# A change to a kernel

A Trainium2 kernel in Tile. Each change is traced through the code before it is run; then its result is given, and at the end why.

## The inputs

From the reference program:

~~~python
kernel_name = 'mk_gps_d2_gnn_r16_2b2e33'
~~~

The reference program's inputs, by name, type and shape:

~~~text
x: float32 [3125, 256]
src: int32 [100000]
dst: int32 [100000]
edge_attr_64: float32 [100000, 64]
L0_gnn_Wq: float32 [256, 256]
L0_gnn_Wk: float32 [256, 256]
L0_gnn_Wv: float32 [256, 256]
L0_gnn_W1: float32 [64, 256]
L0_gnn_b1: float32 [256]
L0_gnn_W2: float32 [256, 8]
L0_gnn_b2: float32 [8]
L0_gnn_Wo: float32 [256, 256]
L0_gnn_bo: float32 [256]
L0_mix_w_qkv: float32 [256, 768]
L0_mix_b_qkv: float32 [768]
L0_mix_kln_g: float32 [32]
L0_mix_kln_b: float32 [32]
L0_mix_vln_g: float32 [32]
L0_mix_vln_b: float32 [32]
L0_mix_w1: float32 [256, 256]
L0_mix_b1: float32 [256]
L0_mix_w2: float32 [256, 256]
L0_mix_b2: float32 [256]
L0_ffn_gate_w: float32 [256, 8]
L0_ffn_gate_b: float32 [8]
L0_ffn_w1: float32 [8, 256, 1024]
L0_ffn_b1: float32 [8, 1024]
L0_ffn_w2: float32 [8, 1024, 256]
L0_ffn_b2: float32 [8, 256]
L1_gnn_W1: float32 [256, 256]
L1_gnn_W2: float32 [256, 256]
L1_gnn_b: float32 [256]
L1_mix_Wqkv: float32 [768, 256]
L1_mix_ln1_g: float32 [256]
L1_mix_ln1_b: float32 [256]
L1_mix_W1: float32 [256, 256]
L1_mix_b1: float32 [256]
L1_mix_W2: float32 [256, 256]
L1_mix_b2: float32 [256]
L1_mix_ln2_g: float32 [256]
L1_mix_ln2_b: float32 [256]
L1_ffn_attention_mask: float32 [8, 1, 1, 256]
L1_ffn_wr: float32 [256, 1]
L1_ffn_br: float32 [1]
L1_ffn_w1: float32 [256, 1024]
L1_ffn_b1: float32 [1024]
L1_ffn_w2: float32 [1024, 256]
L1_ffn_b2: float32 [256]
~~~

## The kernel

This version passes the check below. Parts that the changes do not touch are left out, as marked.

~~~python
import math
from contextlib import ExitStack
from itertools import zip_longest
import concourse.bass as bass
import concourse.tile as tile
from concourse import mybir
from concourse._compat import with_exitstack
F32 = mybir.dt.float32
BF16 = mybir.dt.bfloat16
I32 = mybir.dt.int32
AF = mybir.ActivationFunctionType
ALU = mybir.AluOpType
AX = mybir.AxisListType
PSUM = bass.MemoryType.PSUM
N, E, D, H, FE = 3125, 100000, 256, 8, 64
HD = D // H
P, T = 125, 25
ET = E // P
G = 8
# ... lines 20 to 23 left out
SKIP = 1.0e6
# ... lines 25 to 27 left out
NE, FF = 8, 1024
CAP = math.ceil(1.25 * N / NE)
DG = D + NE
KSEL = N // 2 - 1
NG, NR, KB = 40, 4, 5
GT = NR * KB
RUN = KB * P
# ... lines 35 to 44 left out
def indirect(idx):
    return bass.IndirectOffsetOnAxis(ap=idx, axis=0)
class Rows:
# ... lines 48 to 50 left out
    def __getitem__(self, at):
        p, t, d = at
        if isinstance(t, slice):
            assert t.start // 10 == (t.stop - 1) // 10
            return self.tiles[t.start // 10][p, slice(t.start % 10, t.start % 10 + t.stop - t.start), d]
# ... lines 56 to 62 left out
def kernel_body(ctx: ExitStack, tc: tile.TileContext, a, out):
# ... lines 64 to 70 left out
    moe_in = dram("moe_in", (NE * CAP, D + 2))
# ... lines 72 to 85 left out
    def evac(o, i, scale=1.0):
# ... lines 87 to 89 left out
        else:
            nc.scalar.activation(o, i, AF.Copy, scale=scale)
# ... lines 92 to 95 left out
    jp = const.tile([128, 128], I32, name="jp")
# ... lines 97 to 120 left out
    for h in range(4):
        s = slice(h * HD, (h + 1) * HD)
# ... lines 123 to 128 left out
    trip = keep.tile([1, 1], I32, name="trip")
    flag = keep.tile([1, 1], I32, name="flag")
    def move(engine, dst, src):
        for r in (slice(0, P // 16 * 16), slice(P // 16 * 16, P)):
# ... lines 133 to 221 left out
    WHOLE = [x1.tile([128, KB, 2 * D + H + 1], F32, name=f"KV{i}") for i in range(3)]
# ... lines 223 to 226 left out
    all_srcs = edges.tile([128, NG * GT], I32, name="srcs")
    nc.gpsimd.memset(all_srcs[96:], 0)
    srcs = all_srcs[:P]
    dl = edges.tile([P, NG * GT], F32, name="dl")
# ... lines 231 to 244 left out
    with tc.tile_pool(name="a1", bufs=1) as a1, tc.tile_pool(name="a2", bufs=2) as a2, \
            tc.tile_pool(name="a3", bufs=1) as a3, tc.tile_pool(name="a4", bufs=2) as a4, \
            tc.tile_pool(name="pa", bufs=1, space=PSUM) as pa:
# ... lines 248 to 261 left out
        for g in range(0, T, 5):
            xn = a2.tile([P, 5, D], F32, name="xn")
            mv, rs = layernorm(a2, xn, X[:, g:g + 5, :], "ln0")
            nc.scalar.activation(mean0[:, g:g + 5], mv[:, :, 0], AF.Copy)
            nc.vector.reciprocal(std[:, g:g + 5], rs)
            nc.scalar.activation(std[:, g:g + 5], std[:, g:g + 5], AF.Copy, bias=1.0)
            for i in range(5):
                nc.gpsimd.tensor_add(X[:, g + i, :], X[:, g + i, :], xn[:, i, :])
            transpose_tokens(pa, xT[:, :, g:g + 5, :], xn)
# ... lines 271 to 274 left out
        def tables():
            with tc.tile_pool(name="c0", bufs=1) as c0:
                RP, RA = NG * NR // 2, 2 * KB
                flat = "(p j) -> p j"
                sr = c0.tile([RP, 2 * RUN], I32, name="sr")
                nc.sync.dma_start(sr, a["src"].rearrange(flat, p=RP))
                dr = c0.tile([RP, 2 * RUN], I32, name="dr")
                nc.sync.dma_start(dr, a["dst"].rearrange(flat, p=RP))
                with tc.tile_pool(name="c1", bufs=1) as c1:
                    nxt = c1.tile([RP, 2 * RUN], I32, name="nxt")
# ... lines 285 to 312 left out
                    nc.scalar.activation(db, df.rearrange("p a e -> p (a e)"), AF.Copy)
                    yield
                    nc.scalar.dma_start(dl_tab.rearrange(flat, p=RP), db)
                    for o, i in ((srcs, sf), (dl, df.rearrange("p a (k e) -> p (a k) e", e=P))):
                        o = o.rearrange("p (q a) -> p q a", a=RA)
                        for a0 in range(0, RA, KB):
                            ps = pa.tile([128, 512], F32, name="prep", bufs=2)[:P, :KB * RP].rearrange("p (k q) -> p k q", k=KB)
                            for k in range(KB):
                                nc.tensor.transpose(ps[:, k, :], i[:, a0 + k, :], ident[:RP, :RP])
                                yield
                            nc.vector.tensor_copy(o[:, :, a0:a0 + KB], ps.rearrange("p k q -> p q k"))
# ... lines 324 to 351 left out
                    for c in range(NR):
                        s = slice(c * W, (c + 1) * W)
# ... lines 354 to 373 left out
                with tc.tile_pool(name="c2", bufs=1) as c2:
# ... lines 375 to 382 left out
                    qi = c2.tile(whole, I32, name="eqi")
# ... lines 384 to 398 left out
                    nc.scalar.activation(rec[:, :, 0], q, AF.Copy)
# ... lines 400 to 414 left out
                    nc.vector.memset(none, -SKIP)
# ... lines 416 to 425 left out
                    for k0 in range(0, NCW, 128):
# ... lines 427 to 435 left out
                        at = c2.tile([128, 1], I32, name="found_i", bufs=2)
# ... lines 437 to 439 left out
                        nc.gpsimd.indirect_dma_start(out=we[:nk].rearrange("p e c -> p (e c)"), out_offset=None, in_=flat_tab,
                                                     in_offset=indirect(at[:nk, 0:1]))
# ... lines 442 to 487 left out
        for t in range(T):
# ... lines 489 to 499 left out
            nc.scalar.activation(q, ps[:P, :D], AF.Copy, scale=1.0 / math.sqrt(HD))
            q3 = a2.tile([P, 3, D], BF16, name="q3", bufs=3)
            for i in range(3):
                nc.scalar.activation(q3[:, i, :], q, AF.Copy)
# ... lines 504 to 509 left out
        for x in (nc.gpsimd.memset(zero[:, :D + 1], 0.0), nc.gpsimd.memset(zero[:, D + 1:], SKIP)):
# ... lines 511 to 514 left out
        nc.gpsimd.dma_start(moe_in[:whole].rearrange("(p k) d -> p k d", p=128),
                            row(zero, [128, whole // 128, D + 2]))
        nc.gpsimd.dma_start(moe_in[whole:], zero[:NE * CAP - whole, :])
# ... lines 518 to 618 left out
    def onehot(pool, g):
        oh = pool.tile([P, GT, W], F32, name="oh")
        nc.vector.tensor_tensor(oh, col(dl[:, g * GT:(g + 1) * GT], [P, GT, W]), row(iota[:P, :W], [P, GT, W]),
                                ALU.is_equal)
        return oh
    def rows_at(pool, firsts, n, after):
        k = firsts.shape[1]
        at = pool.tile([1, k], I32, name=f"at{k}", bufs=4)
# ... lines 627 to 632 left out
    def to_window(pool, psum, seg, g, n, then=lambda i: i):
        u = pool.tile([128, n], F32, name="u")
        nc.scalar.activation(u, seg, AF.Copy)
# ... lines 636 to 640 left out
    with tc.tile_pool(name="l1", bufs=1) as l1, tc.tile_pool(name="l2", bufs=2) as l2, \
            tc.tile_pool(name="pl", bufs=1, space=PSUM) as pl:
# ... lines 643 to 653 left out
        WHOLE = WHOLE + [l1.tile([128, KB, 2 * D + H + 1], F32, name=f"KV{i}") for i in range(3, NKV)]
# ... lines 655 to 669 left out
        before = [None]
# ... lines 671 to 675 left out
        def load_features(g):
            for r in (slice(0, PF // 16 * 16), slice(PF // 16 * 16, PF)):
                nc.sync.dma_start(EF[g % 2][r, :FJ, :].rearrange("p j f -> p (j f)"), efv[r, g, :])
        def turn_features(g):
            efT = efTs[g] = l2.tile([128, PF, F2], F32, name="efT")
            for i0 in range(0, F2, 4):
                ni = min(4, F2 - i0)
                tps = pl.tile([128, 4, 128], F32, name="tr", bufs=2)
# ... lines 684 to 687 left out
                nc.scalar.activation(efT[:, :, i0:i0 + ni], tps[:, :ni, :PF].rearrange("f i p -> f p i"), AF.Copy)
        def hidden(g, k):
# ... lines 690 to 692 left out
            ps = pl.tile([128, 2, 512], F32, name="hidden")
            for s in range(2):
                f = slice(s * FE, (s + 1) * FE)
# ... lines 696 to 700 left out
        def score(g, b):
            i0, ni = SC[b]
            q = P // FJ
            sps = pl.tile([128, 3, P], F32, name="score")
            for c in range(2):
                for r in range(NR):
                    p0 = (r * KB + i0) * q
# ... lines 708 to 711 left out
        def turn_scores(g, b):
            i0, ni = SC[b]
            if b == 0:
                biases[g] = l2.tile([P, NR, KB, H], F32, name="bias")
            tps = pl.tile([128, 4, 128], F32, name="tr", bufs=2)
            for i in range(ni):
                pe(nc.tensor.transpose(tps[:P, i, :], scts[g, b][:, i, :], ident))
            nc.scalar.activation(biases[g][:, :, i0:i0 + ni, :].rearrange("p r i h -> p i r h"),
                                 tps[:P, :ni, :].rearrange("p i (r w) -> p i r w", w=W)[:, :, :, :H], AF.Copy)
        iotas = {}
        for part, n in (("hi", 2 * -(-HI // 2)), ("lo", LO)):
            iotas[part] = l1.tile([P, n], BF16, name="iota_" + part)
            nc.gpsimd.iota(iotas[part], pattern=[[1, n]], base=0, channel_multiplier=0, allow_small_or_imprecise_dtypes=True)
        bank = pl.tile([128, 512], F32, name="seg")
        seg, count = bank[:, :D + H + 1], bank[:HI, 384:384 + LO]
        def digits(g):
            ohs = []
            for part, op, by in (("hi", ALU.logical_shift_right, 6), ("lo", ALU.bitwise_and, LO - 1)):
                digit = l2.tile([P, GT], I32, name="digit")
                nc.vector.tensor_single_scalar(digit, srcs[:, g * GT:(g + 1) * GT], by, op=op)
                twice = l2.tile([P, GT, 2], BF16, name="twice")
                nc.vector.tensor_copy(twice, col(digit, [P, GT, 2]))
                ohs.append(l2.tile([P, GT, iotas[part].shape[1]], BF16, name="oh_" + part, bufs=1))
                one_hots(ohs[-1], iotas[part], twice)
# ... lines 736 to 738 left out
        def counts(ohs):
            for i in range(GT):
                pe(nc.tensor.matmul(count, ohs[0][:, i, :HI], ohs[1][:, i, :], start=i == 0, stop=i == GT - 1))
            nc.vector.tensor_add(deg, deg, count)
        outs = {}
        def turn_output(g):
            o = outs[g]
            tps = pl.tile([128, 2, 256], F32, name="tr", bufs=2)
# ... lines 747 to 749 left out
            nc.scalar.activation(outs[g], tps[:, :, :WG], AF.Copy)
        def project(g):
            oT = outs.pop(g)
            ps = pl.tile([128, 512], F32, name="tr", bufs=2)
# ... lines 754 to 756 left out
            nc.scalar.activation(ow[:, :DG], ps[:, :DG], AF.Copy)
            at = rows_at(l2, first[:1, g * NR:g * NR + 1], WG, ow[:1, :1])[0]
            nc.sync.dma_start(o_tab[at, :], ow[:, :D])
            nc.sync.dma_start(og_tab[at, :], ow[:, D:])
        ows = {}
        top = l1.tile([128, H], F32, name="top0")
        nc.vector.memset(top, NEG)
        last = None
        nkv = 0
        tops = []
        load_features(0)
        load_features(1)
        turn_features(0)
        for k in range(6):
            hidden(0, k)
        for b in range(2):
            score(0, b)
            turn_scores(0, b)
        turn_features(1)
        for g in range(NG):
            more = g + 1 < NG
            if g + 2 < NG:
                load_features(g + 2)
            oh = onehot(l2, g)
            dlb, q3 = DLB[g % 2], Q3[g % 2]
            at = rows_at(l2, first[:1, g * NR:(g + 1) * NR], W, tops[g - 2][:1, :1] if g > 1 else None)
            for k in range(NR):
                i, rows = k // 2, slice(k % 2 * WQ, k % 2 * WQ + W)
                nc.sync.dma_start(dlb[rows, i, :], rows_of(dl_tab[(g * NR + k) * RUN:(g * NR + k + 1) * RUN], W))
                nc.sync.dma_start(q3[rows, i].rearrange("p k d -> p (k d)"), q_tab[at[k], :])
            ohT = l2.tile([128, 2, RUN], BF16, name="ohT")
            nc.vector.tensor_scalar(ohT, dlb, nthq, None, op0=ALU.is_equal)
            ohs = digits(g)
            sc = l2.tile([P, GT, H], F32, name="sc")
            kvs = []
            for z in range(2):
                pair = []
                for r in range(2 * z, 2 * z + 2):
                    kv, whole = KV[nkv % NKV], WHOLE[nkv % NKV]
                    nkv += 1
                    pair.append(kv)
                    for i in range(KB):
                        e = g * GT + r * KB + i
                        nc.gpsimd.indirect_dma_start(out=whole[:, i, :2 * D], out_offset=None, in_=kv_tab,
                                                     in_offset=indirect(all_srcs[:, e:e + 1]))
                kvs += pair
                for u, i0 in enumerate(range(0, KB, 2)):
                    nt = min(2, KB - i0)
                    pss = [pl.tile([P, 2, D], F32, name="qe", bufs=2) for _ in pair]
                    for i in range(nt):
                        for k in range(3):
                            for r, ps in enumerate(pss):
                                w = slice(r * WQ, (r + 1) * WQ)
                                pe(nc.tensor.matmul(ps[:, i, :], ohT[w, z, (i0 + i) * P:(i0 + i + 1) * P], q3[w, z, k, :],
                                                    start=k == 0, stop=k == 2))
                    for kv, ps in zip(pair, pss):
                        nc.vector.tensor_mul(kv[:, i0:i0 + nt, :D], kv[:, i0:i0 + nt, :D], ps[:, :nt, :])
                    if more:
                        hidden(g + 1, 3 * z + u)
                if g:
                    (project if z else turn_output)(g - 1)
                if not more and z:
                    for i in range(0, T, 5):
                        move(nc.sync, X[:, i:i + 5, :], xrows[:, i:i + 5, :])
                for r, kv in enumerate(pair):
                    r0 = (2 * z + r) * KB
                    nc.vector.tensor_reduce(sc[:, r0:r0 + KB, :], kv[:, :, :D].rearrange("p g (h d) -> p g h d", d=HD),
                                            AX.X, ALU.add)
            nc.vector.tensor_add(sc, sc, biases[g].rearrange("p r i h -> p (r i) h"))
            mp = l2.tile([P, H], F32, name="mp")
            nc.vector.tensor_reduce(mp, sc.rearrange("p j h -> p h j"), AX.X, ALU.max)
            if more:
                score(g + 1, 0)
            counts(ohs)
            tps = pl.tile([128, 512], F32, name="tr", bufs=2)
            pe(nc.tensor.transpose(tps[:H, :P], mp, ident[:P, :P]))
            mh = l2.tile([H, 1], F32, name="mh")
            nc.vector.tensor_reduce(mh, tps[:H, :P], AX.X, ALU.max)
            if more:
                score(g + 1, 1)
            tps = pl.tile([128, 512], F32, name="tr", bufs=2)
            pe(nc.tensor.matmul(tps[:, :H], mh.to_broadcast([H, 128]), ident[:H, :H], start=True, stop=True))
            old, top = top, l2.tile([128, H], F32, name="top", bufs=4)
# ... lines 840 to 855 stand in the diff
                                            start=i == 0, stop=i == KB - 1))
            if g:
                cps = pl.tile([128, 512], F32, name="tr", bufs=2)
                pe(nc.tensor.matmul(cps[:1, :D + H + 1], sel[:, g - 1:g], last, start=True, stop=True))
                f = l2.tile([1, H], F32, name="f")
                nc.vector.tensor_sub(f, old[:1], top[:1])
                nc.scalar.activation(f, f, AF.Exp)
                car = l2.tile([1, D + H + 1], F32, name="car")
                nc.vector.tensor_tensor(car[:, :D].rearrange("p (h d) -> p h d", d=HD),
                                        cps[:1, :D].rearrange("p (h d) -> p h d", d=HD), col(f, [1, H, HD]), ALU.mult)
                nc.vector.tensor_mul(car[:, D:D + H], cps[:1, D:D + H], f)
                nc.vector.tensor_copy(car[:, D + H:], cps[:1, D + H:D + H + 1])
            if more:
                turn_scores(g + 1, 0)
                turn_scores(g + 1, 1)
            U = l2.tile([WG, D + H + 1], F32, name="U")
            nc.scalar.activation(U, to_window(l2, pl, seg, g, D + H + 1, pe), AF.Copy)
            if g + 2 < NG:
                turn_features(g + 2)
            if g:
                nc.vector.tensor_add(U[:1, :], U[:1, :], car)
            last = U
            den = U[:, D:D + H]
            low = l2.tile([WG, H], F32, name="low")
            nc.vector.tensor_scalar(low, den, LOWEST, U[:, D + H:], op0=ALU.is_lt, op1=ALU.mult)
            nc.vector.tensor_max(gap, gap, low)
            rd = l2.tile([WG, H], F32, name="rd")
            nc.vector.tensor_scalar_max(rd, den, TINY)
            nc.vector.reciprocal(rd, rd)
            o = outs[g] = l2.tile([WG, D], F32, name="o")
            nc.vector.tensor_tensor(o.rearrange("p (h d) -> p h d", d=HD),
                                    U[:, :D].rearrange("p (h d) -> p h d", d=HD), col(rd, [WG, H, HD]), ALU.mult)
            ows[g] = l2.tile([WG, DG + 1], F32, name="ow")
            nc.vector.tensor_scalar(ows[g][:, DG:], U[:, D + H:], 0.0, None, op0=ALU.is_gt)
        turn_output(NG - 1)
        project(NG - 1)
        nc.sync.dma_start(node_tab[2].rearrange("(p j) -> p j", j=LO), deg)
        nc.sync.dma_start(outdeg, node_tab[2, :N].rearrange("(p t) -> p t", t=T))
        many = l1.tile([HI, 1], F32, name="many")
        nc.vector.tensor_reduce(many, deg, AX.X, ALU.max)
        nc.vector.tensor_scalar(many, many, 256.0, None, op0=ALU.is_gt)
        nc.vector.tensor_max(bad[:HI], bad[:HI], many)
        wide = l1.tile([128, 1], F32, name="wide")
        nc.vector.tensor_reduce(wide, gap, AX.X, ALU.max)
        nc.vector.tensor_max(bad, bad, wide)
        tps = pl.tile([128, 512], F32, name="tr", bufs=2)
        nc.tensor.transpose(tps[:1, :128], bad, ident)
        worst = l1.tile([1, 1], F32, name="worst")
        nc.vector.tensor_reduce(worst, tps[:1, :128], AX.X, ALU.max)
        nc.vector.tensor_scalar(flag, worst, 0.0, None, op0=ALU.is_gt)
    def block_indices(pool, step):
        v = pool.tile([P, T], F32, name="v")
        nc.vector.tensor_scalar(v, nblk, step, None, op0=ALU.is_gt)
        b = pool.tile([P, T], F32, name="b")
        nc.vector.tensor_scalar(b, bstart, step, float(NBLK - 1), op0=ALU.add, op1=ALU.subtract)
        nc.vector.tensor_mul(b, b, v)
        bi = pool.tile([P, T], I32, name="bi")
        nc.vector.tensor_scalar_add(bi, b, float(NBLK - 1))
        return bi
    with tc.If(nc.values_load(flag[0:1, 0:1], min_val=0, max_val=1)):
        with tc.tile_pool(name="qp", bufs=1) as qp:
            Q = qp.tile([P, T, D], F32, name="Q")
            with tc.tile_pool(name="q3p", bufs=1) as q3p:
                qq = q3p.tile([P, T, 3, D], BF16, name="qq")
                nc.sync.dma_start(qq.rearrange("p t i d -> p t (i d)"),
                                  q_tab[:N].rearrange("(p t) c -> p t c", t=T))
                nc.vector.tensor_add(Q, qq[:, :, 0, :], qq[:, :, 1, :])
                nc.vector.tensor_add(Q, Q, qq[:, :, 2, :])
            with tc.tile_pool(name="ed", bufs=1) as ed:
                dsti = ed.tile([P, ET], I32, name="dsti")
                nc.sync.dma_start(dsti, a["dst"].rearrange("(p j) -> p j", j=ET))
                srci = ed.tile([P, ET], I32, name="srci")
                nc.sync.dma_start(srci, a["src"].rearrange("(p j) -> p j", j=ET))
                fill = ed.tile([128, 100, ROW], F32, name="fill")
                nc.gpsimd.memset(fill[:, :, :H], NEG)
                nc.gpsimd.memset(fill[:, :, H:], SKIP)
                nc.scalar.dma_start(rec_tab.rearrange("(p a r) c -> p a (r c)", p=128, r=100),
                                    fill.rearrange("p r c -> p (r c)")[:, None, :].to_broadcast([128, 10, 100 * ROW]))
                digit = ed.tile([P, ET], I32, name="digit")
                digits = {}
                for name, eids in (("d", dsti),):
                    for part, op, by in (("hi", ALU.logical_shift_right, 6), ("lo", ALU.bitwise_and, LO - 1)):
                        nc.vector.tensor_single_scalar(digit, eids, by, op=op)
                        f = ed.tile([P, ET], F32, name=name + part)
                        nc.vector.tensor_copy(f, digit)
                        digits[name + part] = f
# ... lines 942 to 954 left out
                with tc.tile_pool(name="b1", bufs=1) as b1, tc.tile_pool(name="b2", bufs=2) as b2, \
                        tc.tile_pool(name="pb", bufs=1, space=PSUM) as pb:
# ... lines 957 to 967 left out
                    nb_i = b1.tile([HI, LO], I32, name="nb_i")
# ... lines 969 to 995 left out
                    nbi2 = b1.tile([P, T], I32, name="nbi2")
# ... lines 997 to 1000 left out
                with tc.tile_pool(name="e1", bufs=1) as e1, tc.tile_pool(name="e2", bufs=2) as e2, \
                        tc.tile_pool(name="e3", bufs=3) as e3, tc.tile_pool(name="pe", bufs=1, space=PSUM) as pe:
# ... lines 1003 to 1012 left out
                    for j in range(0, ET, G):
# ... lines 1014 to 1028 left out
                        nc.scalar.activation(hiT, ops[:, :, :P], AF.Copy)
# ... lines 1030 to 1049 left out
                        place = e2.tile([P, G], I32, name="place")
# ... lines 1051 to 1056 left out
                        nc.scalar.activation(efT, tps, AF.Copy)
# ... lines 1058 to 1064 left out
                        sps = pe.tile([P, G, H], F32, name="score")
# ... lines 1066 to 1070 left out
                        for i in range(G):
                            s = nc.gpsimd.indirect_dma_start(out=rec_tab, out_offset=indirect(place[:, i:i + 1]),
                                                             in_=rec[:, i, :], in_offset=None)
                            tc.declare_no_dep(s.ins, group="places", reason="each edge has its own place")
                            tc.add_to_no_dep_group("places", s.ins)
            with tc.tile_pool(name="y1", bufs=1) as l1, tc.tile_pool(name="y2", bufs=2) as l2, \
                    tc.tile_pool(name="y3", bufs=3) as l3, tc.tile_pool(name="py", bufs=2, space=PSUM) as pl:
                acc = l1.tile([P, T, D], F32, name="acc")
                nc.gpsimd.memset(acc, 0.0)
                den = l1.tile([P, T, H], F32, name="den")
                nc.vector.memset(den, 0.0)
                mx = l1.tile([P, T, H], F32, name="mx")
                nc.vector.memset(mx, NEG)
                step = l1.tile([P, 1], F32, name="step")
                nc.vector.memset(step, 0.0)
                NB = 3
                KV = [l1.tile([P, G, 2 * D], F32, name=f"KV{i}") for i in range(NB)]
                for t in KV:
                    nc.vector.memset(t, 0.0)
                n = nc.values_load(trip, min_val=0, max_val=E)
                with tc.For_i(0, n, 1):
                    bi = block_indices(l2, step)
                    nc.vector.tensor_scalar_add(step, step, 1.0)
                    for t in range(T):
                        rec = l3.tile([P, G, ROW], F32, name="rec")
                        nc.gpsimd.indirect_dma_start(out=rec.rearrange("p g c -> p (g c)"), out_offset=None, in_=blk_tab,
                                                     in_offset=indirect(bi[:, t:t + 1]))
                        si = l3.tile([P, G], I32, name="si")
                        nc.vector.tensor_copy(si, rec[:, :, H])
                        kv = KV[t % NB]
                        for s in range(G):
                            nc.gpsimd.indirect_dma_start(out=kv[:, s, :], out_offset=None, in_=kv_tab,
                                                         in_offset=indirect(si[:, s:s + 1]), bounds_check=N - 1,
                                                         oob_is_err=False)
                        prod = l2.tile([P, G, D], F32, name="prod")
                        nc.vector.tensor_mul(prod, kv[:, :, :D], row(Q[:, t, :], [P, G, D]))
                        sc = l2.tile([P, G, H], F32, name="sc")
                        nc.vector.tensor_reduce(sc.rearrange("p g h -> p (g h)"),
                                                prod.rearrange("p g (h d) -> p (g h) d", d=HD), AX.X, ALU.add)
                        nc.vector.tensor_add(sc, sc, rec[:, :, :H])
                        m = l2.tile([P, H], F32, name="m")
                        nc.vector.tensor_reduce(m, sc.rearrange("p g h -> p h g"), AX.X, ALU.max)
                        nc.vector.tensor_max(m, m, mx[:, t, :])
                        old = l2.tile([P, H], F32, name="old")
                        nc.vector.tensor_sub(old, mx[:, t, :], m)
                        nc.scalar.activation(old, old, AF.Exp)
                        nc.vector.tensor_copy(mx[:, t, :], m)
                        nc.vector.tensor_sub(sc, sc, row(m, [P, G, H]))
                        ex = l2.tile([P, G, H], F32, name="ex")
                        nc.scalar.activation(ex, sc, AF.Exp)
                        es = l2.tile([P, H], F32, name="es")
                        nc.vector.tensor_reduce(es, ex.rearrange("p g h -> p h g"), AX.X, ALU.add)
                        nc.vector.tensor_mul(den[:, t, :], den[:, t, :], old)
                        nc.vector.tensor_add(den[:, t, :], den[:, t, :], es)
                        wv = l2.tile([P, G, D], F32, name="prod")
                        nc.vector.tensor_tensor(wv.rearrange("p g (h d) -> p g h d", d=HD),
                                                kv[:, :, D:].rearrange("p g (h d) -> p g h d", d=HD),
                                                ex[:, :, :, None].to_broadcast([P, G, H, HD]), ALU.mult)
                        ps = pl.tile([P, D], F32, name="ps")
                        mm(ps, [(ident[:P, :P], wv[:, s, :]) for s in range(G)])
                        at = acc[:, t, :].rearrange("p (h d) -> p h d", d=HD)
                        nc.vector.tensor_mul(at, at, col(old, [P, H, HD]))
                        nc.vector.tensor_add(acc[:, t, :], acc[:, t, :], ps)
                nc.vector.tensor_scalar_max(den, den, TINY)
                nc.vector.reciprocal(den, den)
                nc.vector.tensor_mul(den, den, col(hasin, [P, T, H]))
                orows, ogrows = (tab[:N].rearrange("(p t) c -> p t c", t=T) for tab in (o_tab, og_tab))
                for t in range(T):
                    o = l2.tile([P, D], F32, name="o")
                    nc.vector.tensor_tensor(o.rearrange("p (h d) -> p h d", d=HD),
                                            acc[:, t, :].rearrange("p (h d) -> p h d", d=HD),
                                            col(den[:, t, :], [P, H, HD]), ALU.mult)
                    oT = l2.tile([128, 2, P], F32, name="oT")
                    transpose_one(pl, oT, o)
                    ps = pl.tile([P, DG], F32, name="pw")
                    mm(ps, [(oT[:, k, :], wo[:, k, :]) for k in range(2)])
                    o = l2.tile([P, DG + 1], F32, name="ow")
                    nc.vector.tensor_copy(o[:, :DG], ps)
                    nc.vector.tensor_copy(o[:, DG:], hasin[:, t:t + 1])
                    nc.sync.dma_start(orows[:, t, :], o[:, :D])
# ... lines 1151 to 1157 stand in the diff
    win_rows = win_tab.rearrange("p (c j o) -> p c j o", c=2, o=2)
    values = g1.tile([128, T * CW], BF16, name="values")
    nc.gpsimd.iota(values, pattern=[[1, T * CW]], base=0, channel_multiplier=0,
                   allow_small_or_imprecise_dtypes=True)
    def build(b, adj, pool, psum, pe=lambda x: x, bufs=4):
        k0, k1 = b * CB // CW, min((b + 1) * CB // CW, NCW)
        ends_of = pool.tile([128, 2, CB // CW * CT, 2], BF16, name="ends_of")
        nc.sync.dma_start(ends_of[:, :, :(k1 - k0) * CT, :], win_rows[:, :, k0 * CT:k1 * CT, :])
        for k in range(k0, k1, 2):
            op = pool.tile([128, 2 * CT, P + 1], BF16, name="op", bufs=bufs)
            oc = pool.tile([128, 2 * CT, T * CW], BF16, name="oc", bufs=bufs)
            for c, oh in enumerate((op, oc)):
                one_hots(oh, values[:, :oh.shape[2]], ends_of[:, c, (k - k0) * CT:(k - k0 + 2) * CT, :])
            ps = psum.tile([P, 2, T * CW], F32, name="build", bufs=bufs)
            for j in range(2 * CT):
                pe(nc.tensor.matmul(ps[:, j // CT, :], op[:, j, :P], oc[:, j, :], start=j % CT == 0,
                                    stop=j % CT == CT - 1))
            at = (k * CW) % CB
            nc.scalar.activation(adj[:, :, at:at + 2 * CW].rearrange("p t (k d) -> p k t d", d=CW),
                                 ps.rearrange("p k (t d) -> p k t d", d=CW), AF.Copy)
            yield
    with_adj = ctx.enter_context(ExitStack())
    odd = with_adj.enter_context(tc.tile_pool(name="adj", bufs=1)).tile([P, T, CB], BF16, name="adj1")
    with tc.tile_pool(name="f1", bufs=1) as f1, tc.tile_pool(name="f2", bufs=2) as f2, \
            tc.tile_pool(name="pf", bufs=2, space=PSUM) as pf:
        orows, ogrows = (tab[:N].rearrange("(p t) c -> p t c", t=T) for tab in (o_tab, og_tab))
        for i, g in enumerate(range(0, T, 5)):
            move(nc.scalar if i % 2 else nc.sync, xn[:, g:g + 5, :], orows[:, g:g + 5, :])
        lgo = f1.tile([P, T, NE + 1], F32, name="lgo")
        nc.scalar.dma_start(lgo, ogrows)
        gbias = load_row(f1, a["L0_ffn_gate_b"], "gbias")
        b1 = load(f1, a["L0_ffn_b1"], [128, NE, 8], "fb1")
        b2 = f1.tile([128, NE, D], F32, name="fb2")
        nc.sync.dma_start(b2.rearrange("p e d -> p (e d)"), rows_of(a["L0_ffn_b2"], 128))
        wts = {}
        def load_expert(e):
            w1 = f2.tile([128, 2, FF], F32, name="w1")
            nc.sync.dma_start(w1, a["L0_ffn_w1"][e].rearrange("(c p) n -> p c n", p=128))
            w2 = f2.tile([128, 8, D], F32, name="w2")
            nc.sync.dma_start(w2, a["L0_ffn_w2"][e].rearrange("(c p) n -> p c n", p=128))
            wts[e] = w1, w2
        load_expert(0)
        load_expert(1)
        for g in range(0, T, 5):
            nc.vector.tensor_add(X[:, g:g + 5, :], X[:, g:g + 5, :], xn[:, g:g + 5, :])
        nc.scalar.activation(hasin, lgo[:, :, NE], AF.Copy)
        mv, rs = layernorm(f1, xn, X, "ln1", scalar=True)
        lg = f1.tile([P, T, NE], F32, name="lg")
        nc.vector.tensor_add(lgx, lgx, lgo[:, :, :NE])
        shift = f1.tile([P, T], F32, name="shift")
        nc.vector.tensor_sub(shift, mv[:, :, 0], mean0)
        nc.vector.tensor_tensor(lg, col(shift, [P, T, NE]), row(gsum, [P, T, NE]), ALU.mult)
        nc.vector.tensor_sub(lg, lgx, lg)
        nc.vector.tensor_mul(lg, lg, col(rs, [P, T, NE]))
        nc.vector.tensor_add(lg, lg, row(gbias, [P, T, NE]))
        S3 = [P, T, NE]
        r1 = f1.tile([P, T], F32, name="r1")
        nc.vector.tensor_reduce(r1, lg, AX.X, ALU.max)
        nc.vector.tensor_sub(lg, lg, col(r1, S3))
        nc.scalar.activation(lg, lg, AF.Exp)
        nc.vector.tensor_reduce(r1, lg, AX.X, ALU.add)
        nc.vector.reciprocal(r1, r1)
        nc.vector.tensor_mul(lg, lg, col(r1, S3))
        prob = f1.tile([P, T], F32, name="prob")
        nc.vector.tensor_reduce(prob, lg, AX.X, ALU.max)
        one = f1.tile(S3, F32, name="one")
        nc.vector.tensor_tensor(one, lg, col(prob, S3), ALU.is_equal)
        nc.vector.tensor_scalar(one, one, -float(NE), float(NE), op0=ALU.mult, op1=ALU.add)
        nc.vector.tensor_add(one, one, row(iota[:P, :NE], S3))
        expert = f1.tile([P, T], F32, name="expert")
        nc.vector.tensor_reduce(expert, one, AX.X, ALU.min)
        nc.vector.tensor_tensor(one, row(iota[:P, :NE], S3), col(expert, S3), ALU.is_equal)
        cum = f1.tile(S3, F32, name="cum")
        nc.vector.tensor_copy(cum[:, 0, :], one[:, 0, :])
        for t in range(1, T):
            nc.vector.tensor_add(cum[:, t, :], cum[:, t - 1, :], one[:, t, :])
        ps = pf.tile([128, 512], F32, name="mm", bufs=2)
        mm(ps[:P, :NE], [(upper[:P, :P], cum[:, T - 1, :])])
        before = f1.tile([P, NE], F32, name="before")
        nc.vector.tensor_copy(before, ps[:P, :NE])
        nc.vector.tensor_add(cum, cum, row(before, S3))
        nc.vector.tensor_mul(cum, cum, one)
        pos = f1.tile([P, T], F32, name="pos")
        nc.vector.tensor_reduce(pos, cum, AX.X, ALU.add)
        nc.vector.tensor_scalar_add(pos, pos, -1.0)
        kept = f1.tile([P, T], F32, name="kept")
        nc.vector.tensor_scalar(kept, pos, float(CAP), None, op0=ALU.is_lt)
        nc.vector.tensor_copy(xw[:, :, D], prob)
        slot = f1.tile([P, T], F32, name="slot")
# ... lines 1247 to 1256 stand in the diff
        adjs = {0: STY.bitcast(BF16)[:P, :T * CB].rearrange("p (t n) -> p t n", n=CB)}
        for _ in build(0, adjs[0], f2, pf, bufs=2):
            pass
        adjs[1] = odd
        second = build(1, odd, f2, pf, bufs=2)
        for _ in range(13):
            next(second)
        SUB = [(0, 128), (128, 128), (256, 128), (384, CAP - 384)]
        big = f1.tile([128, D], F32, name="big")
        nc.gpsimd.memset(big, 10000.0)
        nbig = f1.tile([128, D], F32, name="nbig")
        nc.gpsimd.memset(nbig, -10000.0)
        for e in range(NE):
            w1, w2 = wts.pop(e)
            bt = f2.tile([128, 2, CAP], F32, name="bt")
            pss = [pf.tile([128, 512], F32, name="tr", bufs=2) for _ in range(2)]
            xes = []
            for s0, ns in SUB:
                xe = f2.tile([128, D + 2], F32, name="xe", bufs=8)
                xes.append(xe)
                nc.sync.dma_start(xe[:ns], moe_in[e * CAP + s0:e * CAP + s0 + ns, :])
                for k in range(2):
                    nc.tensor.transpose(pss[k][:, s0:s0 + ns], xe[:ns, k * 128:(k + 1) * 128], ident[:ns, :ns])
            for k in range(2):
                evac(bt[:, k, :], pss[k][:, :CAP])
            hT = []
            for f in range(8):
                hT.append(f2.tile([128, CAP], F32, name="hT", bufs=10))
                ps = pf.tile([128, 512], F32, name="mm", bufs=2)
                mm(ps[:, :CAP], [(w1[:, k, f * 128:(f + 1) * 128], bt[:, k, :]) for k in range(2)])
                nc.scalar.activation(hT[f], ps[:, :CAP], AF.Relu, bias=b1[:, e, f:f + 1])
            for _ in range(4):
                next(second, None)
            for (s0, ns), xe in zip(SUB, xes):
                ps = pf.tile([128, 512], F32, name="mm", bufs=2)
                mm(ps[:ns, :D], [(hT[f][:, s0:s0 + ns], w2[:, f, :]) for f in range(8)])
                who = f2.tile([128, 1], I32, name="who", bufs=4)
                nc.vector.tensor_copy(who[:ns], xe[:ns, D + 1:])
                y = f2.tile([128, D], F32, name="y", bufs=3)
                nc.vector.tensor_add(y[:ns], ps[:ns, :D], b2[:ns, e, :])
                nc.vector.tensor_scalar(y[:ns], y[:ns], xe[:ns, D:D + 1], None, op0=ALU.mult)
                r = f2.tile([128, D], F32, name="yr", bufs=3)
                nc.gpsimd.memset(r[:ns], 0.0)
                ok = f2.tile([128, D], I32, name="ok")
                nc.vector.tensor_tensor(ok[:ns], y[:ns], y[:ns], ALU.is_equal)
                nc.vector.copy_predicated(r[:ns], ok[:ns], y[:ns])
                for op, bound, by in ((ALU.is_gt, FLT_MAX, big), (ALU.is_lt, -FLT_MAX, nbig)):
                    ok = f2.tile([128, D], I32, name="ok")
                    nc.vector.tensor_scalar(ok[:ns], y[:ns], bound, None, op0=op)
                    nc.vector.copy_predicated(r[:ns], ok[:ns], by[:ns])
                s = nc.gpsimd.indirect_dma_start(out=y_tab, out_offset=indirect(who[:ns, 0:1]), in_=r[:ns], in_offset=None,
                                                 bounds_check=N - 1, oob_is_err=False)
                tc.declare_no_dep(s.ins, group="results", reason="each token has one result")
                tc.add_to_no_dep_group("results", s.ins)
            if e + 2 < NE:
                load_expert(e + 2)
    ST = STY[:, :2 * T * P].rearrange("f (c t p) -> f c t p", c=2, p=P)
    rod = g1.tile([P, T], F32, name="rod")
    nc.vector.tensor_scalar_max(rod, outdeg, 1.0)
    nc.scalar.activation(rod, rod, AF.Sqrt)
    nc.vector.reciprocal(rod, rod)
    with tc.tile_pool(name="m1", bufs=1) as m1, tc.tile_pool(name="m2", bufs=2) as m2, \
            tc.tile_pool(name="pm", bufs=2, space=PSUM) as pm:
        f3 = m1.tile([P, T, 3, D], BF16, name="f3")
        yrows = y_tab.rearrange("(p t) d -> p t d", t=T)
        for g in range(0, T, 5):
            r = slice(g, g + 5)
            y = m2.tile([P, 5, D], F32, name="yg")
            move(nc.scalar if g % 2 else nc.sync, y, yrows[:, r, :])
            nc.vector.tensor_add(X[:, r, :], X[:, r, :], y)
            layernorm(m2, xn[:, r, :], X[:, r, :], "ln2", scalar=True)
            rest = [m2.tile([P, 5, D], F32, name=f"rest{i}", bufs=2 - i) for i in range(2)]
            for i in range(5):
                t = g + i
                nc.scalar.activation(f3[:, t, 0, :], xn[:, t, :], AF.Copy, scale=rod[:, t:t + 1])
                nc.vector.scalar_tensor_tensor(rest[0][:, i, :], xn[:, t, :], rod[:, t:t + 1], f3[:, t, 0, :], op0=ALU.mult,
                                               op1=ALU.subtract)
            nc.scalar.activation(f3[:, r, 1, :], rest[0], AF.Copy)
            nc.vector.tensor_sub(rest[1], rest[0], f3[:, r, 1, :])
            nc.scalar.activation(f3[:, r, 2, :], rest[1], AF.Copy)
# ... lines 1337 to 1365 left out
    with tc.If(nc.values_load(flag[0:1, 0:1], min_val=0, max_val=1)):
        with tc.tile_pool(name="sp", bufs=1) as sp, tc.tile_pool(name="z1", bufs=1) as z1, \
                tc.tile_pool(name="z2", bufs=2) as z2, tc.tile_pool(name="z3", bufs=3) as z3, \
                tc.tile_pool(name="pz", bufs=2, space=PSUM) as pz:
            S = sp.tile([P, T, D], F32, name="SA")
            feat_rows = feat_tab[:N].rearrange("(p t) d -> p t d", t=T)
            for t in range(T):
                f = z2.tile([P, D], F32, name="feat")
                nc.vector.tensor_scalar(f, xn[:, t, :], rod[:, t:t + 1], None, op0=ALU.mult)
# ... lines 1375 to 1382 left out
            with tc.For_i(0, n, 1):
                bi = block_indices(z2, step)
                nc.vector.tensor_scalar_add(step, step, 1.0)
                for t in range(T):
                    rec = z3.tile([P, G, ROW], F32, name="rec")
                    nc.gpsimd.indirect_dma_start(out=rec.rearrange("p g c -> p (g c)"), out_offset=None, in_=blk_tab,
                                                 in_offset=indirect(bi[:, t:t + 1]))
                    si = z3.tile([P, G], I32, name="si")
                    nc.vector.tensor_scalar_min(si, rec[:, :, H], float(N))
                    ft = z3.tile([P, G, D], F32, name="ft")
                    for s in range(G):
                        nc.gpsimd.indirect_dma_start(out=ft[:, s, :], out_offset=None, in_=feat_tab,
                                                     in_offset=indirect(si[:, s:s + 1]))
# ... lines 1396 to 1400 left out
    with tc.tile_pool(name="h1", bufs=1) as h1, tc.tile_pool(name="h2", bufs=2) as h2, \
            tc.tile_pool(name="ph", bufs=1, space=PSUM) as ph:
        xT = h1.tile([128, 2, T, P], F32, name="xT")
        transpose_tokens(ph, xT, xn)
# ... lines 1405 to 1416 left out
        f1 = load_w(h1, a["L1_ffn_w1"], "fw1")
# ... lines 1418 to 1421 left out
        br = load_row(g1, a["L1_ffn_br"], "br")
# ... lines 1423 to 1431 left out
        def elu1(dst, ps, pool, name, bufs=2):
            lo = pool.tile(list(dst.shape), F32, name=name, bufs=bufs)
            nc.vector.tensor_scalar_min(lo, ps, 0.0)
            nc.scalar.activation(lo, lo, AF.Exp)
# ... lines 1436 to 1440 left out
        for t in range(T):
# ... lines 1442 to 1446 left out
            nc.scalar.activation(vt[:, :, :128], ps[:P, D:].rearrange("p (c e) -> p c e", c=2), AF.Copy)
# ... lines 1448 to 1503 left out
        def mixer(t0, nt):
# ... lines 1505 to 1512 left out
            for i, t in enumerate(ts):
# ... lines 1514 to 1522 left out
                nc.vector.tensor_add(x1[:, i, :], x1[:, i, :], xn[:, t, :])
# ... lines 1524 to 1549 left out
        w = g1.tile([P, T], F32, name="w")
        Y = STY[:P].rearrange("p (t d) -> p t d", d=D)
        def ffn(t0, nt, pieces=False):
# ... lines 1553 to 1569 left out
            def first(hT, i0, n, fs):
                for f in fs:
                    ps = bank()
                    mmp(ps[:, :n * P], [(f1[:, k, f * 128:(f + 1) * 128], bt[:, k, i0 * P:(i0 + n) * P]) for k in range(2)])
# ... lines 1574 to 1600 left out
        for i, (t0, nt) in enumerate(order):
            steps = mixer(t0, nt)
            for slot in range(3):
# ... lines 1604 to 1608 left out
                if i and slot == 0:
# ... lines 1610 to 1616 left out
        part = small("part", I32)
        nc.gpsimd.iota(part, pattern=[[0, 1]], base=0, channel_multiplier=1)
        cands = small("cands", I32, (128, len(digits)))
        for i, (shift, n) in enumerate(digits):
            nc.vector.tensor_scalar(cands[:, i:i + 1], part, n - 1, shift, op0=ALU.bitwise_and,
                                    op1=ALU.logical_shift_left)
        best, thr, turn_, cand, low = (small(n, I32) for n in ("best", "thr", "turn", "cand", "low"))
# ... lines 1624 to 1679 left out
        chosen = small("chosen", I32, (P, T))
        nc.vector.tensor_copy(chosen, more)
        ov = out.rearrange("(p t) d -> p t d", t=T)
        for g in range(5):
            r = slice(5 * g, 5 * g + 5)
# ... lines 1685 to 1721 left out
~~~

## The check

Each version is built for the chip and then run in the instruction-level simulator with its race detector on. The run must end, and the outputs must be finite and agree with the reference within bounds. A version can fail by a data race, a semaphore race, a deadlock, NaN or inf, wrong values, a read of memory that it has not written, or a refusal by the build. The simulator fills memory that was never written with NaN and refuses most reads of bytes that still belong to an earlier tile. Tile gives a tile its slot at its first write; tiles of one tag take their slots in the order in which the code first writes them, while other ready work may be reordered; a deadlock over slots is found when the kernel is built. The race detector takes semaphore waits and drains, with what follows from them, as order. Queue order serves between TensorE's matmuls and transposes, except in the row-tile case below; on another engine it does not order a compute instruction's write after an earlier compute instruction's read, whatever the distance. It also counts as data races, when nothing orders them, two engines on one PSUM bank and 32-partition quadrant, reads included; two matmuls from different row tiles of one tiling mode into one bank and quadrant; and two Pool instructions in which different Q7 cores both read or both write the same 16 partitions, the cores being counted from each operand's start partition. A wait on an engine's compute instruction covers its earlier compute instructions. Most reads of SBUF or PSUM bytes last written under another tensor's name are refused, padding included.

## Change 1, to the kernel above

~~~diff
--- before.py
+++ after.py
@@ -840,16 +840,12 @@
             nc.vector.tensor_max(top, old, tps[:, :H])
             tops.append(top)
             nc.vector.tensor_sub(sc, sc, row(top[:P], [P, GT, H]))
-            exps = pl.tile([128, 3, P], F32, name="score")[:P].rearrange("p a b -> p (a b)")
-            exps = exps[:, :GT * H].rearrange("p (j h) -> p j h", h=H)
             for z in range(2):
-                part = slice(2 * z * KB, 2 * (z + 1) * KB)
-                nc.scalar.activation(exps[:, part, :], sc[:, part, :], AF.Exp)
                 for r in range(2 * z, 2 * z + 2):
-                    ex = exps[:, r * KB:(r + 1) * KB, :]
+                    ex = kvs[r][:, :, 2 * D:2 * D + H]
+                    nc.scalar.activation(ex, sc[:, r * KB:(r + 1) * KB, :], AF.Exp)
                     v = kvs[r][:, :, D:2 * D].rearrange("p g (h d) -> p g h d", d=HD)
                     nc.vector.tensor_tensor(v, v, ex[:, :, :, None].to_broadcast([P, KB, H, HD]), ALU.mult)
-                    nc.scalar.activation(kvs[r][:, :, 2 * D:2 * D + H], ex, AF.Copy)
                 for i in range(KB):
                     for r in range(2 * z, 2 * z + 2):
                         pe(nc.tensor.matmul(seg[r * W:(r + 1) * W, :], oh[:, r * KB + i, :], kvs[r][:, i, D:],
@@ -1151,7 +1147,8 @@
                     nc.sync.dma_start(ogrows[:, t, :], o[:, D:])
     with_edges.close()
     g1 = ctx.enter_context(tc.tile_pool(name="g1", bufs=1))
-    xw = g1.tile([P, T, D + 2], F32, name="xn")
+    all_xw = g1.tile([128, T, D + 2], F32, name="xn")
+    xw = all_xw[:P]
     nc.gpsimd.iota(xw[:, :, D + 1], pattern=[[1, T]], base=0, channel_multiplier=T, allow_small_or_imprecise_dtypes=True)
     xn = xw[:, :, :D]
     STY = g1.tile([128, T * D], F32, name="STY")
@@ -1247,10 +1244,11 @@
         nc.vector.tensor_scalar_mul(slot, expert, float(CAP))
         nc.vector.tensor_add(slot, slot, pos)
         nc.vector.tensor_scalar(kept, kept, -SKIP, SKIP, op0=ALU.mult, op1=ALU.add)
-        pi = f1.tile([P, T], I32, name="pi")
-        nc.vector.tensor_add(pi, slot, kept)
+        all_pi = f1.tile([128, T], I32, name="pi")
+        nc.gpsimd.memset(all_pi[96:], int(SKIP))
+        nc.vector.tensor_add(all_pi[:P], slot, kept)
         for t in range(T):
-            s = nc.gpsimd.indirect_dma_start(out=moe_in, out_offset=indirect(pi[:, t:t + 1]), in_=xw[:, t, :],
+            s = nc.gpsimd.indirect_dma_start(out=moe_in, out_offset=indirect(all_pi[:, t:t + 1]), in_=all_xw[:, t, :],
                                              in_offset=None, bounds_check=NE * CAP - 1, oob_is_err=False)
             tc.declare_no_dep(s.ins, group="slots", reason="each token has its own slot")
             tc.add_to_no_dep_group("slots", s.ins)
~~~

### Trace

1. The diff, hunk by hunk.
- Hunk 1: the PSUM tile `exps` (pool `pl`, tag "score") goes. `Exp` now writes straight into SBUF, `kvs[r][:, :, 2 * D:2 * D + H]`, once per `r`. The multiply reads `ex` from there, and the ScalarE `Copy` goes.
- Hunk 2: the tile "xn" in pool `g1` grows from `[125, 25, 258]` to `[128, 25, 258]` as `all_xw`; `xw` becomes the view `all_xw[:P]`.
- Hunk 3: the index tile "pi" in `f1` grows from `[125, 25]` to `[128, 25]` int32. A GpSimd memset of partitions 96 to 127 is added, and the scatter into `moe_in` takes 128 index rows and 128 source rows.

2. Hunk 1, shapes and indices. `WHOLE` tiles are `[128, KB, 2 * D + H + 1]`, that is `[128, 5, 521]`. The line that forms `KV` is left out; the passing code multiplies `kv[:, i0:i0 + nt, :D]` with a `[P, 2, D]` PSUM tile, so `kv` has 125 partitions. Then `ex` is `[125, 5, 8]`, columns 512 to 519. Its input `sc[:, r * KB:(r + 1) * KB, :]` is `[125, 5, 8]`: rows 0 to 4 for r = 0, 5 to 9 for r = 1, 10 to 14 for r = 2, 15 to 19 for r = 3. The old code took `exps[:, r * KB:(r + 1) * KB, :]` of the same numbering and copied it to the same columns. The values in columns 512 to 519 are therefore the same exponentials.

3. Hunk 1, overlap and legality. Does the multiply read what it overwrites? `v` is columns 256 to 511 and `ex` is columns 512 to 519 of the same tile, so they are disjoint. ScalarE may write fp32 to SBUF. The multiply now has two SBUF inputs; both are views of `kvs[r]` and start on the same partition, so the condition for a hang between VectorE instructions, inputs starting in different quadrants, is not met. `broadcast` of `ex` to `[125, 5, 8, 32]` matches `v`.

4. Hunk 1, order. Are the four buffers of one group distinct? `nkv` runs 0 to 3 for g = 0, 80 to 83 for g = 20 and 156 to 159 for g = 39. `NKV` is left out, but `kvs` already held four live buffers until the `seg` matmuls, and that use is unchanged. `Exp` writes columns 512 to 519 before the multiply and before the matmul reading `kvs[r][:, i, D:]`; these are accesses to one tile, which Tile orders with semaphores. The earlier matmul reads of the reused buffer precede this write, as they preceded the removed `Copy`. Column 520 is not touched by the hunk.

5. Hunk 1, the removed tile. Tag "score" has one slot. The removed slot waits are `Exp` waiting for the release of the `sps` of `score(g + 1, 1)`, and the next `sps` waiting for the release of `exps`. The remaining sequence is `sps` after `sps`, each waiting for its predecessor's release. The readers of `sps` in `score` are left out. A tile taken out of a one-slot chain leaves its neighbours in the order that they already had through it, so no cycle over slots comes from it.

6. Hunk 2, space and views. Bytes per partition stay 25 × 258 × 4 = 25,800; only the partition count rises. `xw` and `xn = xw[:, :, :D]` keep 125 partitions, so every later user sees its old shape.

7. Hunk 3, the index tile. `nc.gpsimd.memset(all_pi[96:], int(SKIP))` writes 1,000,000 to partitions 96 to 127, starting on a quadrant boundary. `nc.vector.tensor_add(all_pi[:P], slot, kept)` then writes partitions 0 to 124. The two overlap on 96 to 124; they are writes to one tile in program order, so the add waits for the memset. Afterwards all 128 × 25 indices are written, and rows 125 to 127 hold 1,000,000. `CAP` is ceil(1.25 × 3125 / 8) = ceil(488.28) = 489, so `bounds_check` is 8 × 489 − 1 = 3911. The three extra indices exceed it, and with `oob_is_err=False` they store nothing. The index side is covered.

8. Hunk 3, the memset's neighbours on GpSimd. Before it in the printed code stands the iota into `values`; after it come the scatters and the memsets of `big` and `nbig`. The scatters read `all_pi` after the VectorE add, which itself waited for the memset, so the Pool write is ordered before them by a wait.

9. Hunk 3, the source. The scatter now reads `in_=all_xw[:, t, :]`, shape `[128, 258]`. Who writes partitions 125 to 127 of the tile "xn" before t = 0? The writers between its allocation and the scatter are all printed:
- `nc.gpsimd.iota(xw[:, :, D + 1], ...)`: column 257, partitions 0 to 124.
- `move(..., xn[:, g:g + 5, :], orows[:, g:g + 5, :])`: its ranges are `slice(0, 112)` and `slice(112, 125)`.
- `layernorm(f1, xn, X, "ln1", scalar=True)`: its body is left out, but it receives only the 125-partition view.
- `nc.vector.tensor_copy(xw[:, :, D], prob)`: column 256, partitions 0 to 124.

No line names `all_xw` except the view and the scatter. The diff pads the index tile with a memset and gives the data tile none.

10. What those bytes hold. Pool `g1` is opened directly after `with_edges.close()`, so its space was either used by earlier pools or never used. For t = 0 the operand covers partitions 125 to 127, 258 × 4 = 1,032 bytes each; t = 12 and t = 24 cover the like bytes at offsets 12,384 and 24,768. None of them was written under the name "xn". The check refuses most reads of bytes last written under another tensor's name, padding included, and a version can fail by a read of memory that it has not written.

11. Does the skipped index cancel the read? The Trainium skill does not say whether a row with an out-of-bounds index is fetched from the source. The instruction's source operand names all 128 partitions regardless of the index values. If the rows count as read, the first scatter is refused. If they were skipped on both sides, nothing from them would reach `moe_in`, since their index is past 3911, and no NaN would spread. The gather with `all_srcs` is no parallel: there the 128-partition tile `whole` is the destination and the padded indices are written.

12. The no-dependency group "slots". Kept tokens have distinct slots `expert * 489 + pos`. The padded rows repeat the index 1,000,000, as dropped tokens may repeat values above `SKIP`; all lie out of bounds and write nothing, so the declaration still holds.

13. Weighing. Hunk 1 keeps values, shapes and order and only removes waits from a chain. The index tile is fully written and ordered. One fault remains: the scatter's source spans partitions 125 to 127 of `all_xw`, which no instruction writes, and this is so on every schedule and for every input. The doubt is only whether skipped rows count as read. The forecast is that the build succeeds and the run stops at the scatter for t = 0 with a read of unwritten or foreign bytes.

Verdict before the run: it reads memory that it has not written, or goes out of bounds (chance of passing: 30 in 100).

### Result

The version read memory that it had not written, or went out of bounds.

~~~text
RuntimeError: Attempt to read data for sbuf tensor xn_34931 (id: 3207) accessed memory that's potentially conflicting with
  - srcs_104 (line 227, id: 28)
~~~

## Trying a fix

Steps 9 and 10 found this. The tensor `xn_34931` is `all_xw`, whose partitions 125 to 127 nothing writes, and its bytes still count as those of `srcs_104`, the tile `all_srcs`. A repair that keeps the 128-row scatters can write those partitions in every column before the first scatter.

~~~diff
--- before.py
+++ after.py
@@ -1149,4 +1149,5 @@
     g1 = ctx.enter_context(tc.tile_pool(name="g1", bufs=1))
     all_xw = g1.tile([128, T, D + 2], F32, name="xn")
+    nc.vector.memset(all_xw[96:], 0.0)
     xw = all_xw[:P]
     nc.gpsimd.iota(xw[:, :, D + 1], pattern=[[1, T]], base=0, channel_multiplier=T, allow_small_or_imprecise_dtypes=True)
~~~

The memset covers partitions 96 to 127 in all 25 × 258 columns, so every scatter reads written bytes. It stands before the iota and all other writers, so partitions 96 to 124 receive their real values afterwards. On VectorE it meets the Pool iota through a wait, so two Pool instructions with different start partitions do not overlap. No space is added. The remaining risk is a fault in hunk 1, such as an ordering change, that the first error hid. Chance of passing: 88 in 100.

The patched version passed the check.

The run confirms that owned bytes in partitions 125 to 127 end the refusal; it was not run on a chip. The patch mainly quiets the check: those rows carry indices past 3911 and store nothing, so `moe_in` gets the same values. It keeps the whole change, but starting at 96 makes the iota and the other writers of partitions 96 to 124 wait for the memset. Hunk 1 was not tested alone.

## Why change 1 failed

The rule is the check's: most reads of bytes last written under another tensor's name are refused, padding included. An index of 1,000,000 against a bound of 3911 does not exempt the source row. Before the change `in_=xw[:, t, :]` named 125 partitions, all of them written. By the code the padded rows are dropped through `oob_is_err=False`, so likely only the checker objects; that was not run on a chip.

The trace in hindsight. The writer list in step 9 decided it, with the rule applied in step 10. The forecast in step 13 that the run stops "at the scatter for t = 0" is left open, since the message gives no t. The result settles the doubt of step 11 for the simulator: there, rows with out-of-bounds indices count as read. It also settles step 10: the bytes belonged to an earlier tile. Steps 2, 4, 5 and 9 leaned on left-out lines (`KV`, `NKV`, the readers of `sps`, the bodies of `move` and `layernorm`). The patched version keeps the first hunk, which supports steps 2, 4 and 5 in the simulator. Step 9 is borne out by the message and by the patch, whose only lasting bytes are those of partitions 125 to 127, since the later writers replace partitions 96 to 124.

To carry over. When tiles are widened so that an indirect scatter spans more partitions, list who writes the added partitions of the source tile as well as of the index tile. Out-of-bounds indices do not exempt those source rows from the check on reads.
